# A change to a kernel

A Trainium2 kernel in raw Bass. Each change is traced through the code before it is run; then its result is given, and at the end why.

## The inputs

The reference program's inputs, by name, type and shape:

~~~text
L0_attn_x: float32 [8, 512, 256]
L0_attn_w_aq: float32 [256, 8, 128]
L0_attn_w_ak: float32 [256, 8, 128]
L0_attn_w_av: float32 [256, 8, 128]
L0_attn_w_ao: float32 [8, 128, 256]
L0_ffn_centroids: float32 [8, 256]
L0_ffn_ln_g: float32 [8, 256]
L0_ffn_ln_b: float32 [8, 256]
L0_ffn_w1: float32 [8, 1024, 256]
L0_ffn_b1: float32 [8, 1024]
L0_ffn_w2: float32 [8, 256, 1024]
L0_ffn_b2: float32 [8, 256]
~~~

## The kernel

This version passes the check below. Parts that the changes do not touch are left out, as marked.

~~~python
from contextlib import ExitStack
import concourse.bass as bass
from concourse import mybir
F32 = mybir.dt.float32
F32R = mybir.dt.float32r
BF16 = mybir.dt.bfloat16
I32 = mybir.dt.int32
U32 = mybir.dt.uint32
ACT = mybir.ActivationFunctionType
ALU = mybir.AluOpType
AX = mybir.AxisListType
P = 128
EPS = 1e-5
B, T, D = 8, 512, 256
H, DH = 8, 128
E, F = 8, 1024
NI = T // P
KC = D // P
FC = F // P
NT = B * NI
NS = NT + E - 1
ROW = 2 * D + 4
POFF = [0, 128, 384, 768]
TOFF = [0, 512, 896, 1152]
CAUSAL = NI * (NI + 1) // 2 * P
CHUNK = [(0, 512), (512, 384), (896, 384)]
C_COS, C_SIN = 0, T
C_IOTA = 2 * T
C_TOK = C_IOTA + P
C_ID = C_TOK + NT
C_MASK = C_ID + P
C_LT = C_MASK + P
C_END = C_LT + P
def build(nc, x, w_q, w_k, w_v, w_o, cent_t, ln_g, ln_b, w1_t, b1, w2_t, b2, consts, out, tok_rows):
    ctx = ExitStack()
    with ctx:
        sem = lambda n: ctx.enter_context(nc.semaphore(n))
# ... lines 38 to 40 left out
        def sb(name, shape, dt):
            n = size[dt]
            for s in shape[1:]:
                n *= s
            t = nc.alloc_sbuf_tensor_at(name, shape, dt, offset=place[0])
            place[0] += (n + 31) // 32 * 32
            assert place[0] <= nc.sbuf_usable_end, (name, place[0])
            return t
        onehot = sb("onehot", [P, NT, E], BF16)
        cst = sb("cst", [P, C_END], F32)
        ident = cst[:, C_ID:C_ID + P]
# ... lines 52 to 60 left out
        tile_exp = sb("tile_exp", [P, NS], I32)
# ... lines 62 to 107 left out
        b1_col = sb("b1_col", [P, E, FC], F32)
        g_col = sb("g_col", [P, E, KC], F32)
        b_col = sb("b_col", [P, E, KC], F32)
        w12 = sb("w12", [P, E, KC * F + FC * D], F32)
        row_in = sb("row_in", [P, 6, ROW], F32)
        row_out = sb("row_out", [P, 3, D], F32)
        ht = sb("ht", [P, 2, KC, P], F32)
        h1 = sb("h1", [P, 2, F], F32)
        h1t = sb("h1t", [P, 2, FC, P], F32)
        yb = sb("yb", [P, 2, D], F32)
        ffn_end = place[0]
        place[0] = routing_at
        tot = sb("tot", [P, E, NT], F32)
# ... lines 121 to 138 left out
        bank = [ctx.enter_context(nc.psum_tensor(f"bank{n}", [P, 512], F32)) for n in range(8)]
        PP = bank[0:2]
        SB = bank[2:4]
        PT = bank[4:7]
        OB = bank[7]
        FZ, FH, FT, FY = bank[0], bank[1:3], bank[3:5], bank[5:7]
        s_const = sem("const_loaded")
        s_wraw = sem("w_raw_loaded")
        s_wsmall = sem("w_small_loaded")
# ... lines 148 to 199 left out
        s_ids = sem("slot_tok_written")
        s_idx = sem("slot_tok_made")
        s_texp = sem("tile_exp_made")
        s_fw = sem("ffn_weights_loaded")
        s_gat = [sem(f"row_gathered{k}") for k in range(6)]
        s_sca = [sem(f"row_scattered{k}") for k in range(3)]
        s_passed = sem("wait_passed")
        s_now = sem("tok_now_made")
        s_zt = sem("zt_written")
        s_ht = sem("ht_made")
        s_h1 = sem("h1_written")
        s_h1a = sem("h1_read_by_act")
        s_h1d = sem("h1_read_by_dve")
        s_hT = sem("h1t_written")
        s_hTa = sem("h1t_read_by_act")
        s_hTd = sem("h1t_read_by_dve")
        s_y = sem("y_written")
        s_yb = sem("y_biased")
        s_comb = sem("row_combined")
        PPN = lambda b: 14 + 30 * b
        UN = lambda b: 4 + 16 * b
        obn = lambda b: 11 * b
        def unit_at(b, h):
            k = h if h < 7 else h - 1
            return UN(b) + 2 * k, PPN(b) + 2 * h, (k + 2) % 4
        def has_units(h, last):
            return h < 6 or (h > 6 and not last)
        def split_k(h, last):
            return h != 7 and (h != 8 or not last)
        ROWS = lambda b: 16 + 48 * b
# ... lines 230 to 232 left out
        block = ctx.enter_context(nc.Block())
        def passed(eng):
            eng.sem_inc(s_passed, 1)
        @block.sync
        def _(sp):
            sp.dma_start(cst[:, :], consts).then_inc(s_const, 16)
            sp.dma_start(xa[:, :, :], x_v[0]).then_inc(s_xa, 16)
# ... lines 240 to 249 left out
            def store_rows(b):
                place_b = rows_v[bass.ds(b, 1)].rearrange("o p i r -> (o p) i r")
                sp.wait_ge(s_skip, 1 * (b + 1))
                passed(sp)
                sp.dma_start(place_b[:, :, D:2 * D], x1[:, :, :]).then_inc(s_rows, 16)
                sp.wait_ge(s_z, 1 * (b + 1))
                passed(sp)
                sp.dma_start(place_b[:, :, 0:D], xn[:, :, :]).then_inc(s_rows, 16)
                sp.wait_ge(s_gate, 1 * (b + 1))
                passed(sp)
                sp.dma_start(place_b[:, :, 2 * D:ROW], gates[:, :, :]).then_inc(s_rows, 16)
            def load_xr(b):
                sp.wait_ge(s_ppread, PPN(b) - 6)
                sp.dma_start(xr[:, :, :], x_v[bass.ds(b, 1)].rearrange("o p i d -> (o p) i d")).then_inc(s_xr, 16)
            def load_xa(b):
                sp.wait_ge(s_xh, b)
                sp.dma_start(xa[:, :, :], x_v[bass.ds(b, 1)].rearrange("o p i d -> (o p) i d")).then_inc(s_xa, 16)
            with sp.Fori(1, B - 1) as b:
                load_xa(b + 1)
                load_xr(b)
                store_rows(b - 1)
            load_xr(B - 1)
            store_rows(B - 2)
            def load_expert(e):
                sp.dma_start(w12[:, e, 0:KC * F].rearrange("p (c f) -> p c f", c=KC),
                             w1_t[e].rearrange("(c p) f -> p c f", p=P)).then_inc(s_fw, 16)
                sp.dma_start(w12[:, e, KC * F:KC * F + FC * D].rearrange("p (c d) -> p c d", c=FC),
                             w2_t[e].rearrange("(c p) d -> p c d", p=P)).then_inc(s_fw, 16)
            sp.wait_ge(s_ppdone, PPN(B - 1) + 12)
            for t, src in ((g_col, ln_g), (b_col, ln_b)):
                sp.dma_start(t[:, :, :], src.rearrange("e (c p) -> p e c", p=P),
                             allow_slow_non_contiguous=True).then_inc(s_fw, 16)
            sp.dma_start(b1_col[:, :, :], b1.rearrange("e (c p) -> p e c", p=P),
                         allow_slow_non_contiguous=True).then_inc(s_fw, 16)
            sp.dma_start(b2_all[:, :, :].rearrange("p e d -> p (e d)"),
                         b2.rearrange("e d -> (e d)").rearrange("(o n) -> o n", o=1).broadcast_to([P, E * D])
                         ).then_inc(s_fw, 16)
            for e in range(3):
                load_expert(e)
            sp.wait_ge(s_score, 32 * B)
            load_expert(3)
            sp.wait_ge(s_ptdone, 24 * B)
            load_expert(4)
            sp.wait_ge(s_ppread, PPN(B - 1) + 16)
            load_expert(5)
            load_expert(6)
            load_expert(7)
            store_rows(B - 1)
        FW = 16 * (4 + 2 * E)
        @block.gpsimd
        def _(pool):
            pool.memset(mhalf[:, :], -0.5).then_inc(s_half, 1)
# ... lines 302 to 306 left out
            def power(k, stat, made, done, n):
                pool.wait_ge(stat, n + 1)
                passed(pool)
                pool.tensor_scalar(veps[k][:, :], mv[k][:, :, 1], EPS, None, ALU.add).then_inc(made, 1)
                pool.wait_ge(made, n + 1)
                pool.tensor_tensor(rstd[k][:, :], veps[k][:, :], mhalf[:, :], ALU.pow).then_inc(done, 1)
            def rope_sum(n, g, kind):
                if kind == 0:
                    pool.wait_ge(s_swap, n + 1)
                    pool.tensor_tensor(rope_s[:, 0, :], rope_s[:, 0, :], cst[:, C_SIN:C_SIN + T],
                                       ALU.mult).then_inc(s_qsin, 2)
                    pool.wait_ge(s_qsin, n + 2)
                    pool.wait_ge(s_ppread, g + 1)
                else:
                    pool.wait_ge(s_kprod, n + 2)
                pool.tensor_tensor(rope_c[:, kind, :], rope_c[:, kind, :], rope_s[:, kind, :],
                                   ALU.add).then_inc(s_rope, 1)
            def qk_rest(n, par, kind):
                pool.wait_ge(s_qkh, n + kind + 1)
                pool.tensor_tensor(qkl[:, par, kind, :], rope_c[:, kind, :], qkh[:, par, kind, :].bitcast(F32),
                                   ALU.subtract).then_inc(s_qkl, 1)
            def skip(b):
                pool.wait_ge(s_xn, b + 1)
                pool.tensor_tensor(x1[:, :, :], x1[:, :, :], xn[:, :, :], ALU.add).then_inc(s_skip, 1)
            def batch(b, first=False, last=False):
                for h in range(H + 1):
                    n, g, par = unit_at(b, h)
                    if split_k(h, last):
                        qk_rest(n - 2, (par - 1) % 4, 1)
                    if has_units(h, last):
                        rope_sum(n, g, 0)
                        qk_rest(n, par, 0)
                        rope_sum(n, g, 1)
                    if h == 2 and not last:
                        power(0, s_xmean, s_xveps, s_xrstd, b + 1)
                power(1, s_nstat, s_nveps, s_nrstd, b)
                skip(b)
                power(2, s_zstat, s_zveps, s_zrstd, b)
            power(0, s_xmean, s_xveps, s_xrstd, 0)
            rope_sum(0, 2, 0)
            qk_rest(0, 0, 0)
            rope_sum(0, 2, 1)
# ... lines 349 to 356 left out
            pool.wait_ge(s_rows, ROWS(B))
            pool.wait_ge(s_idx, 1)
            def gather(j, k, again=None):
                if again is not None:
                    pool.wait_ge(s_sca[k % 3], 16 * again)
                pool.tensor_copy(tok_now[:, k % 6:k % 6 + 1], slot_tok[:, bass.ds(j, 1)]).then_inc(s_now, 1)
                pool.wait_ge(s_now, j + 1)
                passed(pool)
# ... lines 365 to 367 left out
            def scatter(j, k):
                pool.wait_ge(s_comb, j + 1)
                passed(pool)
                pool.indirect_dma_start(out_v, bass.IndirectOffsetOnAxis(ap=tok_now[:, k % 6:k % 6 + 1], axis=0),
                                        row_out[:, k % 3, :], None, bounds_check=B * T - 1, oob_is_err=False
                                        ).then_inc(s_sca[k % 3], 16)
# ... lines 374 to 389 left out
        def _(act):
# ... lines 391 to 399 left out
            def xt_head(g):
                for c in range(KC):
                    act.wait_ge(s_ppdone, g + c + 1)
                    act.activation(xth[:, c, :], PP[c][:, :], ACT.Copy).then_inc(s_xth, 1)
            def v_head(g, m):
                act.wait_ge(s_ppdone, g + 1)
                act.activation(vh[:, m // 2, (m % 2) * 512:(m % 2) * 512 + 512], PP[m % 2][:, :],
                               ACT.Copy).then_inc(s_vh, 1)
            def swap(n, g, kind):
                act.wait_ge(s_ppdone, g + kind + 1)
                if not (isinstance(n, int) and n + kind < 2):
                    act.wait_ge(s_rope, n + kind - 1)
                act.activation(rope_s[0:64, kind, :], PP[kind][64:128, :], ACT.Copy)
                act.activation(rope_s[64:128, kind, :], PP[kind][0:64, :], ACT.Copy).then_inc(s_swap, 1)
            def qk_head(n, par, kind):
                act.wait_ge(s_rope, n + kind + 1)
                act.activation(qkh[:, par, kind, :], rope_c[:, kind, :], ACT.Copy).then_inc(s_qkh, 1)
            def exps(b, h, i):
                n = 32 * b + 4 * h + i
                act.wait_ge(s_max, n + 1)
                act.activation(prob[:, h % 2, POFF[i]:POFF[i] + (i + 1) * P], SB[i % 2][:, 0:(i + 1) * P], ACT.Exp,
                               bias=negmax[:, h % 2, i:i + 1], scale=1.0,
                               accum_out=denom[:, h % 2, i:i + 1]).then_inc(s_exp, 1)
            def pt_head(b, h, c):
                act.wait_ge(s_ptdone, 24 * b + 3 * h + c + 1)
                lo, w = CHUNK[c]
                act.activation(pth[:, lo:lo + w], PT[c][:, 0:w], ACT.Copy).then_inc(s_pth, 1)
            def o_out(b, h):
                act.wait_ge(s_obdone, obn(b) + h + 1)
                act.activation(ot[:, h, :], OB[:, :], ACT.Copy).then_inc(s_obread, 1)
            def xn_out(n, c):
                act.wait_ge(s_obdone, n + 1)
                act.activation(xnt[:, c, :], OB[:, :], ACT.Copy).then_inc(s_obread, 1)
            def aff_out(n):
                act.wait_ge(s_obdone, n + 1)
                act.activation(aff[:, :, :], OB[:, 0:NI * E].rearrange("p (i e) -> p i e", i=NI),
                               ACT.Copy).then_inc(s_obread, 1)
            def gate_exp(b):
                act.wait_ge(s_top, b + 1)
                act.activation(ealpha[:, :], top[:, :, 0], ACT.Exp, scale=-1.0).then_inc(s_ea, 1)
            def batch(b, last=False):
                ob = obn(b)
                for h in range(H + 1):
                    n, g, par = unit_at(b, h)
                    unit = has_units(h, last)
                    if h < H:
                        exps(b, h, 0)
                    if h >= 2:
                        o_out(b, h - 2)
                    if h < H:
                        exps(b, h, 1)
                    if split_k(h, last):
                        qk_head(n - 2, (par - 1) % 4, 1)
                    if unit:
                        swap(n, g, 0)
                    if h == 6 and not last:
                        xt_head(g)
                    if h < H:
                        exps(b, h, 2)
                    if h >= 1:
                        for c in range(3):
                            pt_head(b, h - 1, c)
                    if unit:
                        swap(n, g, 1)
                    if unit and h > 0:
                        qk_head(n, par, 0)
                    if h < H:
                        exps(b, h, 3)
                    if h == 0:
                        qk_head(n, par, 0)
                    if h == 3 and not (isinstance(b, int) and b == 0):
                        gate_exp(b - 1)
                o_out(b, H - 1)
                if last:
                    xn_out(ob + 8, 0)
                    xn_out(ob + 9, 1)
                    aff_out(ob + 10)
                else:
                    for m in range(2 * NI):
                        v_head(PPN(b) + 18 + m + (0 if m < 2 else NI), m)
                        if m == 4:
                            xn_out(ob + 8, 0)
                        if m == 5:
                            xn_out(ob + 9, 1)
                        if m == 6:
                            aff_out(ob + 10)
# ... lines 486 to 499 left out
                batch(b)
            batch(B - 1, last=True)
            gate_exp(B - 1)
            def h1_out(j, k):
                act.wait_ge(s_h1, 2 * j + 1)
                act.activation(h1[:, k % 2, 0:512], FH[0][:, :], ACT.Copy).then_inc(s_h1a, 1)
            def h1t_out(j, k, e):
                act.wait_ge(s_hT, 2 * j + 1)
                for c in range(4):
                    ins = act.activation(h1t[:, k % 2, c, :], FT[0][:, c * P:(c + 1) * P], ACT.Relu,
                                         bias=b1_col[:, bass.ds(e, 1), c:c + 1].rearrange("p a b -> p (a b)"),
                                         scale=1.0)
                ins.then_inc(s_hTa, 1)
            act.wait_ge(s_texp, 1)
            act.wait_ge(s_fw, FW)
            def tile(j, k):
                e = act.value_load(tile_exp[0:1, bass.ds(j, 1)], min_val=0, max_val=E - 1)
                h1_out(j, k)
                h1t_out(j, k, e)
            with act.Fori(0, NS // 6) as it:
                for k in range(6):
                    tile(6 * it + k, k)
            for j in range(NS - 3, NS):
                tile(j, j)
        @block.tensor
        def _(pe):
            def mm3(out_ap, lh, ll, rh, rl, start, stop):
                pe.matmul(out_ap, ll, rh, start=start, stop=False)
                pe.matmul(out_ap, lh, rl, start=False, stop=False)
                return pe.matmul(out_ap, lh, rh, start=False, stop=stop)
            def pp_free(g):
                if not (isinstance(g, int) and g < 2):
                    pe.wait_ge(s_ppread, g - 1)
            def xt(b, g):
                pe.wait_ge(s_xh, b + 1)
                for c in range(KC):
                    pp_free(g + c)
                    for i in range(NI):
                        mm = pe.transpose(PP[c][:, i * P:(i + 1) * P], xh[:, i, c * P:(c + 1) * P], ident)
                    mm.then_inc(s_ppdone, 1)
            def unit_project(g, kind, head, new_batch=False):
                if new_batch:
# ... lines 542 to 580 left out
            def ob_free(n):
                if not (isinstance(n, int) and n == 0):
                    pe.wait_ge(s_obread, n)
# ... lines 584 to 602 left out
            def xn_turn(b, n, c):
                if c == 0:
                    pe.wait_ge(s_xn, b + 1)
                ob_free(n)
                for i in range(NI):
                    mm = pe.transpose(OB[:, i * P:(i + 1) * P], xn[:, i, c * P:(c + 1) * P], ident)
                mm.then_inc(s_obdone, 1)
# ... lines 610 to 616 left out
            def batch(b, last=False):
                ob, pp = obn(b), PPN(b)
                for h in range(H + 1):
                    _, g, _ = unit_at(b, h)
                    unit = has_units(h, last)
                    head = h + 2 if h < 6 else h - 7
                    if h < H:
                        score(b, h, 0)
                    if h >= 2:
                        attend(b, h - 2)
                    if h < H:
                        score(b, h, 1)
                    if unit:
                        unit_project(g, 0, head, h == 7)
                    if h == 6 and not last:
                        xt(b + 1, g)
                    if h < H:
                        score(b, h, 2)
                    if h >= 1:
                        for c in range(3):
                            turn_probs(b, h - 1, c)
                    if unit:
                        unit_project(g + 1, 1, head)
                    if h < H:
                        score(b, h, 3)
                if not last:
                    v_project(pp + 18, 0)
                attend(b, H - 1)
                if not last:
                    v_project(pp + 19, 1)
                o0 = pp + (20 if not last else 12)
                for i in range(NI):
                    out_project(b, o0 + i, i)
                if last:
                    xn_turn(b, ob + 8, 0)
                    xn_turn(b, ob + 9, 1)
                    affinity(ob + 10)
                else:
                    for m in range(2, 2 * NI):
                        v_project(pp + 22 + m, m)
                        if m == 4:
                            xn_turn(b, ob + 8, 0)
                        if m == 5:
                            xn_turn(b, ob + 9, 1)
                        if m == 6:
                            affinity(ob + 10)
# ... lines 663 to 679 left out
            pe.matmul(SB[0][:, 0:NT * E], lower_b[:, :], oh, start=True, stop=True)
            pe.matmul(SB[1][:, 0:NT * E], ones_b[:, :], oh, start=True, stop=True).then_inc(s_count, 1)
            for t in range(NT):
                if t % 4 == 0:
# ... lines 684 to 686 left out
                if t % 4 == 3:
                    mm.then_inc(s_routeb, 1)
            def turn_z(j, k, used):
                pe.wait_ge(s_gat[k % 6], 16 * used + 16)
                if not (isinstance(j, int) and j == 0):
                    pe.wait_ge(s_ht, j)
                for c in range(KC):
                    mm = pe.transpose(FZ[:, c * P:(c + 1) * P], row_in[:, k % 6, c * P:(c + 1) * P], ident)
                mm.then_inc(s_zt, 1)
            def up(j, k, e):
                pe.wait_ge(s_ht, j + 1)
                if not (isinstance(j, int) and j == 0):
                    pe.wait_ge(s_h1a, j)
                for half in range(2):
                    if half == 1 and not (isinstance(j, int) and j == 0):
                        pe.wait_ge(s_h1d, j)
                    for c in range(KC):
                        mm = pe.matmul(FH[half][:, :], ht[:, k % 2, c, :],
                                       w12[:, bass.ds(e, 1), c * F + half * 512:c * F + half * 512 + 512
                                           ].rearrange("p o f -> p (o f)"),
                                       start=(c == 0), stop=(c == KC - 1))
                    mm.then_inc(s_h1, 1)
            def turn_h(j, k):
                for half in range(2):
                    if half == 0:
                        pe.wait_ge(s_h1a, j + 1)
                    else:
                        pe.wait_ge(s_h1d, j + 1)
                    if not (isinstance(j, int) and j == 0):
                        pe.wait_ge(s_hTa if half == 0 else s_hTd, j)
                    for c in range(4):
                        mm = pe.transpose(FT[half][:, c * P:(c + 1) * P],
                                          h1[:, k % 2, half * 512 + c * P:half * 512 + (c + 1) * P], ident)
                    mm.then_inc(s_hT, 1)
            def down(j, k, e):
                if not (isinstance(j, int) and j == 0):
                    pe.wait_ge(s_yb, j)
                for c in range(FC):
                    if c == 0:
                        pe.wait_ge(s_hTa, j + 1)
                    if c == 4:
                        pe.wait_ge(s_hTd, j + 1)
                    mm = pe.matmul(FY[k % 2][:, 0:D], h1t[:, k % 2, c, :],
                                   w12[:, bass.ds(e, 1), KC * F + c * D:KC * F + (c + 1) * D
                                       ].rearrange("p o d -> p (o d)"),
                                   start=(c == 0), stop=(c == FC - 1))
                mm.then_inc(s_y, 1)
            pe.wait_ge(s_texp, 1)
            pe.wait_ge(s_fw, FW)
            def expert(j):
                return pe.value_load(tile_exp[0:1, bass.ds(j, 1)], min_val=0, max_val=E - 1)
            e0 = expert(0)
            turn_z(0, 0, 0)
            up(0, 0, e0)
            e1 = expert(1)
            turn_h(0, 0)
            turn_z(1, 1, 0)
            def step(j, k, used, e_j, e_next):
                up(j + 1, k + 1, e_next)
                turn_z(j + 2, k + 2, used)
                down(j, k, e_j)
                e_after = expert(j + 2)
                turn_h(j + 1, k + 1)
                return e_next, e_after
            for j in range(3):
                e0, e1 = step(j, j, (j + 2) // 6, e0, e1)
            with pe.Fori(0, NS // 6 - 1) as it:
                ea, eb = expert(6 * it + 3), expert(6 * it + 4)
                for k in range(6):
                    ea, eb = step(6 * it + 3 + k, 3 + k, it + (k + 5) // 6, ea, eb)
            e0, e1 = expert(NS - 6), expert(NS - 5)
            for j in range(NS - 6, NS - 2):
                e0, e1 = step(j, j, (j + 2) // 6, e0, e1)
            up(NS - 1, NS - 1, e1)
            down(NS - 2, NS - 2, e0)
            turn_h(NS - 1, NS - 1)
            down(NS - 1, NS - 1, e1)
        @block.vector
        def _(dve):
            def norm_stats(k, src, made):
                for i in range(NI):
                    ins = dve.bn_stats(stats[k][:, i, :], src[:, i, :])
                ins.then_inc(made, 1)
            def norm_aggr(k, own, n, made):
                dve.wait_ge(own, n)
                passed(dve)
                for i in range(NI):
                    ins = dve.bn_aggr(mv[k][:, i, :], stats[k][:, i, :])
                ins.then_inc(made, 1)
            def norm_apply(k, dst, src, rdy, n, made):
                dve.wait_ge(rdy, n)
                for i in range(NI):
                    ins = dve.tensor_scalar(dst[:, i, 0:D], src[:, i, :], mv[k][:, i, 0:1], rstd[k][:, i:i + 1],
                                            ALU.subtract, ALU.mult)
                ins.then_inc(made, 1)
            def ln_x_stats(b):
                dve.wait_ge(s_xa, 16 * (b + 1))
                norm_stats(0, xa, s_lnx)
                norm_aggr(0, s_lnx, b + 1, s_xmean)
            def ln_x(b, g):
                if g is not None:
                    dve.wait_ge(s_ppdone, g)
                norm_apply(0, xh, xa, s_xrstd, b + 1, s_xh)
            def xt_rest(b):
                for c in range(KC):
                    dve.wait_ge(s_xth, 2 * b + c + 1)
                    dve.tensor_tensor(xtl[:, c, :], PP[c][:, :], xth[:, c, :].bitcast(F32),
                                      ALU.subtract).then_inc(s_ppread, 1)
            def times_cos(n, kind):
                dve.wait_ge(s_swap, n + kind + 1)
                if not (isinstance(n, int) and n + kind < 2):
                    dve.wait_ge(s_qkl, n + kind - 1)
                dve.tensor_tensor(rope_c[:, kind, :], PP[kind][:, :], cst[:, C_COS:C_COS + T],
                                  ALU.mult).then_inc(s_ppread, 1)
            def k_products(n):
                times_cos(n, 1)
                dve.tensor_tensor(rope_s[:, 1, :], rope_s[:, 1, :], cst[:, C_SIN:C_SIN + T],
                                  ALU.mult).then_inc(s_kprod, 2)
            def v_rest(b, m):
                dve.wait_ge(s_vh, 8 * b + m + 1)
                at = slice((m % 2) * 512, (m % 2) * 512 + 512)
                dve.tensor_tensor(vl[:, m // 2, at], PP[m % 2][:, :], vh[:, m // 2, at].bitcast(F32),
                                  ALU.subtract).then_inc(s_ppread, 1)
            def row_max(b, h, i):
                n = 32 * b + 4 * h + i
                dve.wait_ge(s_score, n + 1)
                dve.tensor_reduce(negmax[:, h % 2, i:i + 1], SB[i % 2][:, 0:(i + 1) * P], AX.X, ALU.max,
                                  negate=True).then_inc(s_max, 1)
# ... lines 815 to 822 left out
            def pt_rest(b, h, c):
                dve.wait_ge(s_pth, 24 * b + 3 * h + c + 1)
                lo, w = CHUNK[c]
                dve.tensor_tensor(ptl[:, lo:lo + w], PT[c][:, 0:w], pth[:, lo:lo + w].bitcast(F32),
                                  ALU.subtract).then_inc(s_ptl, 1)
            def residual(b, g, i):
                if i == 0:
                    dve.wait_ge(s_xr, 16 * (b + 1))
                dve.wait_ge(s_ppdone, g + 1)
                dve.tensor_tensor(x1[:, i, :], PP[i % 2][:, 0:D], xr[:, i, :], ALU.add).then_inc(s_ppread, 1)
# ... lines 833 to 849 left out
            def gate(b):
                dve.wait_ge(s_ea, b + 1)
                dve.tensor_scalar(ealpha1[:, :], ealpha[:, :], 1.0, None, ALU.add).then_inc(s_ea1, 1)
                dve.wait_ge(s_ea1, b + 1)
                dve.reciprocal(gates[:, :, 0], ealpha1[:, :]).then_inc(s_gate, 1)
# ... lines 855 to 864 left out
            def batch(b, first=False, last=False):
                pp = PPN(b)
                for h in range(H + 1):
                    n, g, _ = unit_at(b, h)
                    unit = has_units(h, last)
                    if h < H:
                        row_max(b, h, 0)
                        row_max(b, h, 1)
                    if h >= 1:
                        scale_probs(b, h - 1)
                    if h < H:
                        row_max(b, h, 2)
                    between(b, h, first, last)
                    if unit:
                        times_cos(n, 0)
                    if h == 6 and not last:
                        xt_rest(b + 1)
                    if h >= 1:
                        for c in range(3):
                            pt_rest(b, h - 1, c)
                    if h < H:
                        row_max(b, h, 3)
                    if unit:
                        k_products(n)
                if not last:
                    v_rest(b + 1, 0)
                    v_rest(b + 1, 1)
                if not first:
                    dve.wait_ge(s_rows, ROWS(b))
                o0 = pp + (20 if not last else 12)
                for i in range(NI):
                    residual(b, o0 + i, i)
                    dve.wait_ge(s_ppread, o0 + i + 1)
                    ins = dve.bn_stats(stats[1][:, i, :], x1[:, i, :])
                ins.then_inc(s_lnn, 1)
                norm_aggr(1, s_lnn, b + 1, s_nstat)
                if not last:
                    v_rest(b + 1, 2)
                norm_apply(1, xn, x1, s_nrstd, b + 1, s_xn)
                if not last:
                    v_rest(b + 1, 3)
                    v_rest(b + 1, 4)
                dve.wait_ge(s_xn, b + 1)
                norm_stats(2, xn, s_lnz)
                if not last:
                    v_rest(b + 1, 5)
                norm_aggr(2, s_lnz, b + 1, s_zstat)
                if not last:
                    v_rest(b + 1, 6)
                dve.wait_ge(s_obdone, obn(b) + 10)
                dve.wait_ge(s_skip, b + 1)
                norm_apply(2, xn, xn, s_zrstd, b + 1, s_z)
                if not last:
                    v_rest(b + 1, 7)
# ... lines 919 to 946 left out
            def own(ins):
                rc[0] += 1
                ins.then_inc(s_dve, 1)
                dve.wait_ge(s_dve, rc[0])
# ... lines 951 to 979 left out
            for g in range(NT // 4):
# ... lines 981 to 987 left out
                dve.tensor_tensor(hot_hi[:, k, :], hot_hi[:, k, :],
                                  wide(cst[:, C_TOK + 4 * g:C_TOK + 4 * g + 4], NS), ALU.mult).then_inc(s_route, 1)
            own(dve.tensor_tensor(below[:, :, :],
                                  tiles_cum[:, :].rearrange("p (o e) -> p o e", o=1).broadcast_to([P, NS, E]),
                                  cst[:, C_IOTA:C_IOTA + NS].rearrange("p (j o) -> p j o", o=1).broadcast_to([P, NS, E]),
                                  ALU.is_le))
            own(dve.tensor_reduce(below_n[:, :], below[:, :, :], AX.X, ALU.add))
            dve.tensor_scalar(tile_exp[:, :], below_n[:, :], float(E - 1), None, ALU.min).then_inc(s_texp, 1)
            dve.wait_ge(s_routeb, NT // 4)
            dve.tensor_scalar(slot_tok[:, :], PT[0][:, 0:NS], float(B * T), None, ALU.add).then_inc(s_idx, 1)
            dve.wait_ge(s_texp, 1)
            dve.wait_ge(s_fw, FW)
            def affine(j, k, e):
                dve.wait_ge(s_zt, j + 1)
                for c in range(KC):
                    ins = dve.tensor_scalar(ht[:, k % 2, c, :], FZ[:, c * P:(c + 1) * P],
                                            g_col[:, bass.ds(e, 1), c:c + 1].rearrange("p a b -> p (a b)"),
                                            b_col[:, bass.ds(e, 1), c:c + 1].rearrange("p a b -> p (a b)"),
                                            ALU.mult, ALU.add)
                ins.then_inc(s_ht, 1)
            def h1_out(j, k):
                dve.wait_ge(s_h1, 2 * j + 2)
                dve.tensor_copy(h1[:, k % 2, 512:1024], FH[1][:, :]).then_inc(s_h1d, 1)
            def h1t_out(j, k, e):
                dve.wait_ge(s_hT, 2 * j + 2)
                for c in range(4, 8):
                    ins = dve.tensor_scalar(h1t[:, k % 2, c, :], FT[1][:, (c - 4) * P:(c - 3) * P],
                                            b1_col[:, bass.ds(e, 1), c:c + 1].rearrange("p a b -> p (a b)"), 0.0,
                                            ALU.add, ALU.max)
                ins.then_inc(s_hTd, 1)
            def combine(j, k, e, again):
                dve.wait_ge(s_y, j + 1)
                dve.tensor_tensor(yb[:, k % 2, :], FY[k % 2][:, 0:D],
                                  b2_all[:, bass.ds(e, 1), :].rearrange("p o d -> p (o d)"),
                                  ALU.add).then_inc(s_yb, 1)
                if again is not None:
                    dve.wait_ge(s_sca[k % 3], 16 * again)
                dve.wait_ge(s_yb, j + 1)
                dve.scalar_tensor_tensor(row_out[:, k % 3, :], yb[:, k % 2, :], row_in[:, k % 6, 2 * D:2 * D + 1],
                                         row_in[:, k % 6, D:2 * D], ALU.mult, ALU.add).then_inc(s_comb, 1)
            def expert(j):
                return dve.value_load(tile_exp[0:1, bass.ds(j, 1)], min_val=0, max_val=E - 1)
            e = expert(0)
            affine(0, 0, e)
            h1_out(0, 0)
            h1t_out(0, 0, e)
            affine(1, 1, expert(1))
            def step(j, k, again, left=3):
                if left > 2:
                    e2 = expert(j + 2)
                if left > 1:
                    h1_out(j + 1, k + 1)
                if left > 2:
                    affine(j + 2, k + 2, e2)
                combine(j, k, expert(j), again)
                if left > 1:
                    h1t_out(j + 1, k + 1, expert(j + 1))
            for j in range(3):
                step(j, j, None)
            with dve.Fori(0, NS // 6 - 1) as it:
# ... lines 1048 to 1051 left out
_INS = ["x", "w_q", "w_k", "w_v", "w_o", "cent_t", "ln_g", "ln_b", "w1_t", "b1", "w2_t", "b2", "consts"]
# ... lines 1053 to 1056 left out
    half = DH // 2
# ... lines 1058 to 1070 left out
def kernel(**inputs):
# ... lines 1072 to 1084 left out
    ins = [nc.dram_tensor(k, arrays[k].shape, F32, kind="ExternalInput").ap() for k in _INS]
    out = nc.dram_tensor("out", (B, T, D), F32, kind="ExternalOutput").ap()
    tok_rows = nc.dram_tensor("tok_rows", (B * T + 1, ROW), F32, kind="Internal").ap()
# ... lines 1088 to 1091 left out
~~~

## The check

Each version is built for the chip and then run in the instruction-level simulator with its race detector on. The run must end, and the outputs must be finite and agree with the reference within bounds. A version can fail by a data race, a semaphore race, a deadlock, NaN or inf, wrong values, a read of memory that it has not written, or a refusal by the build. The simulator fills memory that was never written with NaN and refuses most reads of bytes that still belong to an earlier tile.

## Change 1, to the kernel above

~~~diff
--- before.py
+++ after.py
@@ -108,13 +108,14 @@
         b1_col = sb("b1_col", [P, E, FC], F32)
         g_col = sb("g_col", [P, E, KC], F32)
         b_col = sb("b_col", [P, E, KC], F32)
-        w12 = sb("w12", [P, E, KC * F + FC * D], F32)
+        w2s = sb("w2s", [P, E, 2, FC * D], F32R)
+        w1r = sb("w1r", [P, 3, KC * F], F32)
         row_in = sb("row_in", [P, 6, ROW], F32)
         row_out = sb("row_out", [P, 3, D], F32)
         ht = sb("ht", [P, 2, KC, P], F32)
-        h1 = sb("h1", [P, 2, F], F32)
-        h1t = sb("h1t", [P, 2, FC, P], F32)
-        yb = sb("yb", [P, 2, D], F32)
+        hid = sb("hid", [P, FC, P], F32)
+        hidh = sb("hidh", [P, 2, FC, P], F32R)
+        hidl = sb("hidl", [P, 2, FC, P], F32R)
         ffn_end = place[0]
         place[0] = routing_at
         tot = sb("tot", [P, E, NT], F32)
@@ -141,7 +142,7 @@
         SB = bank[2:4]
         PT = bank[4:7]
         OB = bank[7]
-        FZ, FH, FT, FY = bank[0], bank[1:3], bank[3:5], bank[5:7]
+        FZ, FH, FY = bank[0], bank[1:5], bank[5:7]
         s_const = sem("const_loaded")
         s_wraw = sem("w_raw_loaded")
         s_wsmall = sem("w_small_loaded")
@@ -200,7 +201,11 @@
         s_ids = sem("slot_tok_written")
         s_idx = sem("slot_tok_made")
         s_texp = sem("tile_exp_made")
-        s_fw = sem("ffn_weights_loaded")
+        s_fsmall = sem("ffn_vectors_loaded")
+        s_w2 = [sem(f"w2_{e}_loaded") for e in range(E)]
+        s_w2h = sem("w2_head_made")
+        s_w2l = [sem("w2_rest_made_by_pool"), sem("w2_rest_made_by_dve")]
+        s_w1 = [sem(f"w1_loaded{k}") for k in range(3)]
         s_gat = [sem(f"row_gathered{k}") for k in range(6)]
         s_sca = [sem(f"row_scattered{k}") for k in range(3)]
         s_passed = sem("wait_passed")
@@ -208,11 +213,9 @@
         s_zt = sem("zt_written")
         s_ht = sem("ht_made")
         s_h1 = sem("h1_written")
-        s_h1a = sem("h1_read_by_act")
-        s_h1d = sem("h1_read_by_dve")
-        s_hT = sem("h1t_written")
-        s_hTa = sem("h1t_read_by_act")
-        s_hTd = sem("h1t_read_by_dve")
+        s_hid = sem("hidden_made")
+        s_hidh = sem("hidden_head_made")
+        s_hidl = sem("hidden_rest_made")
         s_y = sem("y_written")
         s_yb = sem("y_biased")
         s_comb = sem("row_combined")
@@ -233,6 +236,10 @@
         block = ctx.enter_context(nc.Block())
         def passed(eng):
             eng.sem_inc(s_passed, 1)
+        def w2_rest(eng, which, e):
+            eng.wait_ge(s_w2h, e + 1)
+            eng.tensor_tensor(w2s[:, e, 1, :], w2s[:, e, 1, :].bitcast(F32), w2s[:, e, 0, :].bitcast(F32),
+                              ALU.subtract).then_inc(s_w2l[which], 1)
         @block.sync
         def _(sp):
             sp.dma_start(cst[:, :], consts).then_inc(s_const, 16)
@@ -270,32 +277,43 @@
                 store_rows(b - 1)
             load_xr(B - 1)
             store_rows(B - 2)
-            def load_expert(e):
-                sp.dma_start(w12[:, e, 0:KC * F].rearrange("p (c f) -> p c f", c=KC),
-                             w1_t[e].rearrange("(c p) f -> p c f", p=P)).then_inc(s_fw, 16)
-                sp.dma_start(w12[:, e, KC * F:KC * F + FC * D].rearrange("p (c d) -> p c d", c=FC),
-                             w2_t[e].rearrange("(c p) d -> p c d", p=P)).then_inc(s_fw, 16)
+            def load_w2(e):
+                sp.dma_start(w2s[:, e, 1, :].bitcast(F32).rearrange("p (c d) -> p c d", c=FC),
+                             w2_t[e].rearrange("(c p) d -> p c d", p=P)).then_inc(s_w2[e], 16)
             sp.wait_ge(s_ppdone, PPN(B - 1) + 12)
             for t, src in ((g_col, ln_g), (b_col, ln_b)):
                 sp.dma_start(t[:, :, :], src.rearrange("e (c p) -> p e c", p=P),
-                             allow_slow_non_contiguous=True).then_inc(s_fw, 16)
+                             allow_slow_non_contiguous=True).then_inc(s_fsmall, 16)
             sp.dma_start(b1_col[:, :, :], b1.rearrange("e (c p) -> p e c", p=P),
-                         allow_slow_non_contiguous=True).then_inc(s_fw, 16)
+                         allow_slow_non_contiguous=True).then_inc(s_fsmall, 16)
             sp.dma_start(b2_all[:, :, :].rearrange("p e d -> p (e d)"),
                          b2.rearrange("e d -> (e d)").rearrange("(o n) -> o n", o=1).broadcast_to([P, E * D])
-                         ).then_inc(s_fw, 16)
+                         ).then_inc(s_fsmall, 16)
             for e in range(3):
-                load_expert(e)
+                load_w2(e)
             sp.wait_ge(s_score, 32 * B)
-            load_expert(3)
+            load_w2(3)
             sp.wait_ge(s_ptdone, 24 * B)
-            load_expert(4)
+            load_w2(4)
             sp.wait_ge(s_ppread, PPN(B - 1) + 16)
-            load_expert(5)
-            load_expert(6)
-            load_expert(7)
+            load_w2(5)
+            load_w2(6)
+            load_w2(7)
             store_rows(B - 1)
-        FW = 16 * (4 + 2 * E)
+            sp.wait_ge(s_texp, 1)
+            sp.wait_ge(s_idx, 1)
+            def load_w1(j, k, wait):
+                e = sp.value_load(tile_exp[0:1, bass.ds(j, 1)], min_val=0, max_val=E - 1)
+                if wait is not None:
+                    sp.wait_ge(s_h1, wait)
+                    passed(sp)
+                sp.dma_start(w1r[:, k % 3, :].rearrange("p (c f) -> p c f", c=KC),
+                             w1_t[bass.ds(e, 1)].rearrange("o (c p) f -> (o p) c f", p=P)).then_inc(s_w1[k % 3], 16)
+            for j in range(3):
+                load_w1(j, j, None)
+            with sp.Fori(1, NS // 3) as it:
+                for k in range(3):
+                    load_w1(3 * it + k, k, 6 * it + 2 * k - 4)
         @block.gpsimd
         def _(pool):
             pool.memset(mhalf[:, :], -0.5).then_inc(s_half, 1)
@@ -339,9 +357,15 @@
                         rope_sum(n, g, 1)
                     if h == 2 and not last:
                         power(0, s_xmean, s_xveps, s_xrstd, b + 1)
+                if last:
+                    w2_rest(pool, 0, 0)
+                    w2_rest(pool, 0, 1)
                 power(1, s_nstat, s_nveps, s_nrstd, b)
                 skip(b)
                 power(2, s_zstat, s_zveps, s_zrstd, b)
+                if last:
+                    for e in range(2, 5):
+                        w2_rest(pool, 0, e)
             power(0, s_xmean, s_xveps, s_xrstd, 0)
             rope_sum(0, 2, 0)
             qk_rest(0, 0, 0)
@@ -437,6 +461,9 @@
             def gate_exp(b):
                 act.wait_ge(s_top, b + 1)
                 act.activation(ealpha[:, :], top[:, :, 0], ACT.Exp, scale=-1.0).then_inc(s_ea, 1)
+            def w2_head(e):
+                act.wait_ge(s_w2[e], 16)
+                act.activation(w2s[:, e, 0, :], w2s[:, e, 1, :].bitcast(F32), ACT.Copy).then_inc(s_w2h, 1)
             def batch(b, last=False):
                 ob = obn(b)
                 for h in range(H + 1):
@@ -471,6 +498,8 @@
                         gate_exp(b - 1)
                 o_out(b, H - 1)
                 if last:
+                    for e in range(3):
+                        w2_head(e)
                     xn_out(ob + 8, 0)
                     xn_out(ob + 9, 1)
                     aff_out(ob + 10)
@@ -500,26 +529,32 @@
                 batch(b)
             batch(B - 1, last=True)
             gate_exp(B - 1)
-            def h1_out(j, k):
-                act.wait_ge(s_h1, 2 * j + 1)
-                act.activation(h1[:, k % 2, 0:512], FH[0][:, :], ACT.Copy).then_inc(s_h1a, 1)
-            def h1t_out(j, k, e):
-                act.wait_ge(s_hT, 2 * j + 1)
-                for c in range(4):
-                    ins = act.activation(h1t[:, k % 2, c, :], FT[0][:, c * P:(c + 1) * P], ACT.Relu,
-                                         bias=b1_col[:, bass.ds(e, 1), c:c + 1].rearrange("p a b -> p (a b)"),
-                                         scale=1.0)
-                ins.then_inc(s_hTa, 1)
+            for e in range(3, E):
+                w2_head(e)
             act.wait_ge(s_texp, 1)
-            act.wait_ge(s_fw, FW)
+            act.wait_ge(s_fsmall, 64)
             def tile(j, k):
                 e = act.value_load(tile_exp[0:1, bass.ds(j, 1)], min_val=0, max_val=E - 1)
-                h1_out(j, k)
-                h1t_out(j, k, e)
-            with act.Fori(0, NS // 6) as it:
+                for half in range(2):
+                    act.wait_ge(s_h1, 2 * j + half + 1)
+                    if not (isinstance(j, int) and j == 0):
+                        act.wait_ge(s_hidl, 2 * j - 1 + half)
+                    for c in range(4 * half, 4 * half + 4):
+                        ins = act.activation(hid[:, c, :], FH[2 * (k % 2) + half][:, (c % 4) * P:(c % 4 + 1) * P],
+                                             ACT.Relu, scale=1.0,
+                                             bias=b1_col[:, bass.ds(e, 1), c:c + 1].rearrange("p a b -> p (a b)"))
+                    ins.then_inc(s_hid, 1)
+                for half in range(2):
+                    act.wait_ge(s_hid, 2 * j + half + 1)
+                    act.activation(hidh[:, k % 2, 4 * half:4 * half + 4, :], hid[:, 4 * half:4 * half + 4, :],
+                                   ACT.Copy).then_inc(s_hidh, 1)
+            tile(0, 0)
+            tile(1, 1)
+            tile(2, 2)
+            with act.Fori(0, NS // 6 - 1) as it:
                 for k in range(6):
-                    tile(6 * it + k, k)
-            for j in range(NS - 3, NS):
+                    tile(6 * it + 3 + k, 3 + k)
+            for j in range(NS - 6, NS):
                 tile(j, j)
         @block.tensor
         def _(pe):
@@ -693,74 +728,55 @@
                 for c in range(KC):
                     mm = pe.transpose(FZ[:, c * P:(c + 1) * P], row_in[:, k % 6, c * P:(c + 1) * P], ident)
                 mm.then_inc(s_zt, 1)
-            def up(j, k, e):
+            def up(j, k, used):
                 pe.wait_ge(s_ht, j + 1)
-                if not (isinstance(j, int) and j == 0):
-                    pe.wait_ge(s_h1a, j)
+                pe.wait_ge(s_w1[k % 3], 16 * used + 16)
                 for half in range(2):
-                    if half == 1 and not (isinstance(j, int) and j == 0):
-                        pe.wait_ge(s_h1d, j)
-                    for c in range(KC):
-                        mm = pe.matmul(FH[half][:, :], ht[:, k % 2, c, :],
-                                       w12[:, bass.ds(e, 1), c * F + half * 512:c * F + half * 512 + 512
-                                           ].rearrange("p o f -> p (o f)"),
-                                       start=(c == 0), stop=(c == KC - 1))
+                    if not (isinstance(j, int) and j < 2):
+                        pe.wait_ge(s_hid, 2 * j - 3 + half)
+                    for c4 in range(4):
+                        for c in range(KC):
+                            at = c * F + (4 * half + c4) * P
+                            mm = pe.matmul(FH[2 * (k % 2) + half][:, c4 * P:(c4 + 1) * P], w1r[:, k % 3, at:at + P],
+                                           ht[:, k % 2, c, :], start=(c == 0), stop=(c == KC - 1))
                     mm.then_inc(s_h1, 1)
-            def turn_h(j, k):
-                for half in range(2):
-                    if half == 0:
-                        pe.wait_ge(s_h1a, j + 1)
-                    else:
-                        pe.wait_ge(s_h1d, j + 1)
-                    if not (isinstance(j, int) and j == 0):
-                        pe.wait_ge(s_hTa if half == 0 else s_hTd, j)
-                    for c in range(4):
-                        mm = pe.transpose(FT[half][:, c * P:(c + 1) * P],
-                                          h1[:, k % 2, half * 512 + c * P:half * 512 + (c + 1) * P], ident)
-                    mm.then_inc(s_hT, 1)
             def down(j, k, e):
-                if not (isinstance(j, int) and j == 0):
-                    pe.wait_ge(s_yb, j)
+                if not (isinstance(j, int) and j < 2):
+                    pe.wait_ge(s_yb, j - 1)
                 for c in range(FC):
-                    if c == 0:
-                        pe.wait_ge(s_hTa, j + 1)
-                    if c == 4:
-                        pe.wait_ge(s_hTd, j + 1)
-                    mm = pe.matmul(FY[k % 2][:, 0:D], h1t[:, k % 2, c, :],
-                                   w12[:, bass.ds(e, 1), KC * F + c * D:KC * F + (c + 1) * D
-                                       ].rearrange("p o d -> p (o d)"),
-                                   start=(c == 0), stop=(c == FC - 1))
+                    if c % 4 == 0:
+                        pe.wait_ge(s_hidl, 2 * j + 1 + c // 4)
+                    w2h, w2l = (w2s[:, bass.ds(e, 1), part, c * D:(c + 1) * D].rearrange("p o d -> p (o d)")
+                                for part in range(2))
+                    mm = mm3(FY[k % 2][:, 0:D], hidh[:, k % 2, c, :], hidl[:, k % 2, c, :], w2h, w2l,
+                             c == 0, c == FC - 1)
                 mm.then_inc(s_y, 1)
             pe.wait_ge(s_texp, 1)
-            pe.wait_ge(s_fw, FW)
             def expert(j):
                 return pe.value_load(tile_exp[0:1, bass.ds(j, 1)], min_val=0, max_val=E - 1)
             e0 = expert(0)
             turn_z(0, 0, 0)
-            up(0, 0, e0)
-            e1 = expert(1)
-            turn_h(0, 0)
+            up(0, 0, 0)
             turn_z(1, 1, 0)
-            def step(j, k, used, e_j, e_next):
-                up(j + 1, k + 1, e_next)
+            pe.wait_ge(s_w2l[0], 5)
+            pe.wait_ge(s_w2l[1], 3)
+            def step(j, k, used, used1, e_j):
+                up(j + 1, k + 1, used1)
                 turn_z(j + 2, k + 2, used)
                 down(j, k, e_j)
-                e_after = expert(j + 2)
-                turn_h(j + 1, k + 1)
-                return e_next, e_after
+                return expert(j + 1)
             for j in range(3):
-                e0, e1 = step(j, j, (j + 2) // 6, e0, e1)
+                e0 = step(j, j, (j + 2) // 6, (j + 1) // 3, e0)
             with pe.Fori(0, NS // 6 - 1) as it:
-                ea, eb = expert(6 * it + 3), expert(6 * it + 4)
+                e0 = expert(6 * it + 3)
                 for k in range(6):
-                    ea, eb = step(6 * it + 3 + k, 3 + k, it + (k + 5) // 6, ea, eb)
-            e0, e1 = expert(NS - 6), expert(NS - 5)
+                    e0 = step(6 * it + 3 + k, 3 + k, it + (k + 5) // 6, 2 * it + (k + 4) // 3, e0)
+            e0 = expert(NS - 6)
             for j in range(NS - 6, NS - 2):
-                e0, e1 = step(j, j, (j + 2) // 6, e0, e1)
-            up(NS - 1, NS - 1, e1)
+                e0 = step(j, j, (j + 2) // 6, (j + 1) // 3, e0)
+            up(NS - 1, NS - 1, (NS - 1) // 3)
             down(NS - 2, NS - 2, e0)
-            turn_h(NS - 1, NS - 1)
-            down(NS - 1, NS - 1, e1)
+            down(NS - 1, NS - 1, expert(NS - 1))
         @block.vector
         def _(dve):
             def norm_stats(k, src, made):
@@ -995,8 +1011,10 @@
             dve.tensor_scalar(tile_exp[:, :], below_n[:, :], float(E - 1), None, ALU.min).then_inc(s_texp, 1)
             dve.wait_ge(s_routeb, NT // 4)
             dve.tensor_scalar(slot_tok[:, :], PT[0][:, 0:NS], float(B * T), None, ALU.add).then_inc(s_idx, 1)
+            for e in range(5, E):
+                w2_rest(dve, 1, e)
             dve.wait_ge(s_texp, 1)
-            dve.wait_ge(s_fw, FW)
+            dve.wait_ge(s_fsmall, 64)
             def affine(j, k, e):
                 dve.wait_ge(s_zt, j + 1)
                 for c in range(KC):
@@ -1005,43 +1023,33 @@
                                             b_col[:, bass.ds(e, 1), c:c + 1].rearrange("p a b -> p (a b)"),
                                             ALU.mult, ALU.add)
                 ins.then_inc(s_ht, 1)
-            def h1_out(j, k):
-                dve.wait_ge(s_h1, 2 * j + 2)
-                dve.tensor_copy(h1[:, k % 2, 512:1024], FH[1][:, :]).then_inc(s_h1d, 1)
-            def h1t_out(j, k, e):
-                dve.wait_ge(s_hT, 2 * j + 2)
-                for c in range(4, 8):
-                    ins = dve.tensor_scalar(h1t[:, k % 2, c, :], FT[1][:, (c - 4) * P:(c - 3) * P],
-                                            b1_col[:, bass.ds(e, 1), c:c + 1].rearrange("p a b -> p (a b)"), 0.0,
-                                            ALU.add, ALU.max)
-                ins.then_inc(s_hTd, 1)
+            def hidden_rest(j, k):
+                for half in range(2):
+                    dve.wait_ge(s_hidh, 2 * j + half + 1)
+                    at = slice(4 * half, 4 * half + 4)
+                    dve.tensor_tensor(hidl[:, k % 2, at, :], hid[:, at, :], hidh[:, k % 2, at, :].bitcast(F32),
+                                      ALU.subtract).then_inc(s_hidl, 1)
             def combine(j, k, e, again):
                 dve.wait_ge(s_y, j + 1)
-                dve.tensor_tensor(yb[:, k % 2, :], FY[k % 2][:, 0:D],
+                dve.tensor_tensor(row_in[:, k % 6, 0:D], FY[k % 2][:, 0:D],
                                   b2_all[:, bass.ds(e, 1), :].rearrange("p o d -> p (o d)"),
                                   ALU.add).then_inc(s_yb, 1)
                 if again is not None:
                     dve.wait_ge(s_sca[k % 3], 16 * again)
                 dve.wait_ge(s_yb, j + 1)
-                dve.scalar_tensor_tensor(row_out[:, k % 3, :], yb[:, k % 2, :], row_in[:, k % 6, 2 * D:2 * D + 1],
+                dve.scalar_tensor_tensor(row_out[:, k % 3, :], row_in[:, k % 6, 0:D], row_in[:, k % 6, 2 * D:2 * D + 1],
                                          row_in[:, k % 6, D:2 * D], ALU.mult, ALU.add).then_inc(s_comb, 1)
             def expert(j):
                 return dve.value_load(tile_exp[0:1, bass.ds(j, 1)], min_val=0, max_val=E - 1)
-            e = expert(0)
-            affine(0, 0, e)
-            h1_out(0, 0)
-            h1t_out(0, 0, e)
+            affine(0, 0, expert(0))
             affine(1, 1, expert(1))
+            hidden_rest(0, 0)
             def step(j, k, again, left=3):
                 if left > 2:
-                    e2 = expert(j + 2)
+                    affine(j + 2, k + 2, expert(j + 2))
                 if left > 1:
-                    h1_out(j + 1, k + 1)
-                if left > 2:
-                    affine(j + 2, k + 2, e2)
+                    hidden_rest(j + 1, k + 1)
                 combine(j, k, expert(j), again)
-                if left > 1:
-                    h1t_out(j + 1, k + 1, expert(j + 1))
             for j in range(3):
                 step(j, j, None)
             with dve.Fori(0, NS // 6 - 1) as it:
~~~

### Trace

**1. The hunks in order.**
- SBUF: `w12`, `h1`, `h1t` and `yb` go; `w2s`, `w1r`, `hid`, `hidh` and `hidl` come.
- PSUM: `FZ` = bank 0, `FH` = banks 1-4, `FY` = banks 5-6; `FT` goes.
- Semaphores: `s_fw` is replaced by `s_fsmall`, `s_w2[8]`, `s_w2h`, `s_w2l[2]` and `s_w1[3]`. The `s_h1a/h1d/hT/hTa/hTd` group is replaced by `s_hid`, `s_hidh` and `s_hidl`.
- SP: loads w2 early, and streams w1 per tile into three slots.
- Pool: `w2_rest` for experts 0-4. ACT: `w2_head` for 0-7, then ReLU and head per tile. DVE: `w2_rest` for 5-7, then `hidden_rest`.
- PE: `up` writes transposed hidden values, `turn_h` goes, and `down` uses `mm3`.
- DVE `combine` writes the biased sum into `row_in[:, k % 6, 0:D]`.

**2. Space.** Per partition the new FFN area is 384 (`b1_col`, `g_col`, `b_col`) + 131072 + 24576 + 12384 + 3072 + 2048 + 4096 + 8192 + 8192 = 194016 bytes. The old one was 384 + 131072 + 12384 + 3072 + 2048 + 8192 + 8192 + 2048 = 167392. Growth is 26624. The Trainium skill's SBUF page gives about 208 KiB usable, 212992 bytes. `cst` takes 1568 × 4 = 6272 and `onehot` 512. `b2_all`, if also in front, takes 8192. That makes 208992, leaving about 4000 for small arrays. The start of the FFN area is left out, so the total stays tight and unproved.

**3. Does w2 overwrite live attention data?** One expert of `w12` was 4096 × 4 = 16384 bytes; one of `w2s` is 2 × 2048 × 4 = 16384. Expert e keeps its byte range, and the SP waits before each load are kept. ACT writes part 0 only after `act.wait_ge(s_w2[e], 16)`, so it inherits those waits. Closed.

**4. w2 split.** ACT's `s_w2h` counts 1..8 in expert order. `w2_rest` waits e + 1, so the overwrite of part 1 follows ACT's read. Pool gives 5 increments and DVE 3, matching `pe.wait_ge(s_w2l[0], 5)` and `pe.wait_ge(s_w2l[1], 3)`. The heads reach PE transitively through these. Input and output of the in-place subtraction have the same pattern. The outputs are F32R and every operand is in SBUF, legal for Pool. The DMA fills an F32 view with no cast, and the rounded value is written before PE reads.

**5. Can the preparation stall?** ACT's heads 0-2 wait for loads after `s_ppdone` at PPN(7) + 12, reached by six pairs of projections. Pool's experts 2-4 come after `power(2...)`, so gating can finish and ACT can reach `w2_head(3)`. SP's loads 5-7 wait for residuals (PPN + 16), which need only older row stores. DVE's 5-7 come after `s_texp` and `s_idx` increments. No cycle.

**6. w1 slots.** NS = 39. SP loads 0, 1, 2, then `Fori(1, 13)` covers j = 3..38. At it = 1, k = 0 the wait is `s_h1` ≥ 2, both halves of up(0). At j = 38 (it = 12, k = 2) it is 72 = 2·35 + 2. PE waits 16·used + 16: j = 3 gives 32; in the loop `2 * it + (k + 4) // 3` equals (6it + 4 + k)//3; j = 38 gives 208 = 13·16. One semaphore serves each slot and the next DMA follows its consumer. Closed. The DRAM view merges a size-one dimension with p, legal as in `load_xa`.

**7. Up and its banks.** `w1r` chunk [128 d, 128 f] as stationary and `ht` [128 d, 128 tokens] as moving give f on partitions, so `b1_col` is a valid bias. Four groups share a bank in sequence, each finished before the next start flag, so clearing bits harms no open sum. up(j) waits `s_hid` 2j−3+half, exactly ACT's read of tile j−2 (j = 2: 1, 2; j = 38: 73, 74). Bank 4 was `PT[0]`; its `slot_tok` read is earlier on DVE than the `s_ht` increments. DVE's `s_idx` instruction also waits `s_routeb`.

**8. Hidden buffers.** ACT for tile j waits `s_hidl` 2j−1+half, DVE's read of that half in tile j−1. Could `hidh[k % 2]` be overwritten during down(j−2)? up(j) is issued after down(j−2); the skill's TensorE page says matmuls complete in program order, and ACT has waited for up(j)'s `s_h1`. DVE's `hidl` follows through `s_hidh`. Closed. down(j) waits `s_hidl` 2j+1 and 2j+2, both correct.

**9. Other reuse.** affine(j+2) waits `s_zt` j+3, from a transpose after up(j+1), so `ht` of tile j is free. down(j) waits `s_yb` j−1, freeing the `FY` bank of j−2. `combine` overwrites the z part of `row_in` after `s_y` j+1, later than turn_z(j) on PE; `s_comb` precedes scatter. The gather's reuse lines are partly left out, but its printed scatter wait also covers this write.

**10. Order over tiles.** step(0): up(1), turn_z(2), down(0); DVE has hidden_rest(0) before step(0), then affine(2), hidden_rest(1), combine(0). Each wait has an earlier producer. A middle trip, it = 0, k = 0: j = 3, up(4) used1 = 1, slot 1, turn_z(5) used 0. Last: steps 33-36, up(38), down(37), down(38). ACT covers 0-2, 3-32, 33-38. No deadlock appears. The `mm3` pairing of low·high, high·low, high·high is right.

**11. The first w1 loads.** They wait `s_texp` and `s_idx` but not `s_rows`, though `store_rows(B - 1)` has only issued DMAs reading `x1`, `xn` and `gates`. The DMA page says two DMAs through one engine are unordered. `w1r` starts where `row_in` did, and that was first written after Pool's `s_rows` wait. Do `x1` or `xn` lie under `w1r`? By step 2 their 8192 bytes barely fit in front, and experts 5-7 load before they are stored, so they lie outside `w2s`. They may be under `w1r`, or higher. The placement is left out, as is any DVE routing wait on `s_rows`. Left open, a real risk of a race.

**12. Weighing.** Every printed count, bank and slot closes. Two open matters remain: space, and `w1r` against the last row stores. The second is the riskiest new access; the printed waits `sp.wait_ge(s_texp, 1)` and `sp.wait_ge(s_idx, 1)` close it for routing data, and for the stores the hidden placement or a hidden wait may. Nothing printed shows an overlap, so the forecast is a pass with limited confidence, a data race next.

Verdict before the run: it passes the check (chance of passing: 60 in 100).

### Result

The version passed the check.

## Why change 1 passed

A near version failed with a data race:

~~~text
RaceCondition: Single-core race (core 0)
WRITE(yb_120) without proper synchronization with prior op READ(yb_120) which is DVE instruction #1527, but this WRITE is only synchronized with DVE instructions through #1526.
[cut]
~~~

From that version to this one:

~~~diff
--- before.py
+++ after.py
@@ -117,5 +117,4 @@
         hidh = sb("hidh", [P, 2, FC, P], F32R)
         hidl = sb("hidl", [P, 2, FC, P], F32R)
-        yb = sb("yb", [P, D], F32)
         ffn_end = place[0]
         place[0] = routing_at
@@ -1033,5 +1032,5 @@
             def combine(j, k, e, again):
                 dve.wait_ge(s_y, j + 1)
-                dve.tensor_tensor(yb[:, :], FY[k % 2][:, 0:D],
+                dve.tensor_tensor(row_in[:, k % 6, 0:D], FY[k % 2][:, 0:D],
                                   b2_all[:, bass.ds(e, 1), :].rearrange("p o d -> p (o d)"),
                                   ALU.add).then_inc(s_yb, 1)
@@ -1039,5 +1038,5 @@
                     dve.wait_ge(s_sca[k % 3], 16 * again)
                 dve.wait_ge(s_yb, j + 1)
-                dve.scalar_tensor_tensor(row_out[:, k % 3, :], yb[:, :], row_in[:, k % 6, 2 * D:2 * D + 1],
+                dve.scalar_tensor_tensor(row_out[:, k % 3, :], row_in[:, k % 6, 0:D], row_in[:, k % 6, 2 * D:2 * D + 1],
                                          row_in[:, k % 6, D:2 * D], ALU.mult, ALU.add).then_inc(s_comb, 1)
             def expert(j):
~~~

The easiest place to break was the scratch for the biased sum. The near version had one `yb` of `[P, D]`, rewritten for every tile. `dve.wait_ge(s_yb, j + 1)` orders the add before its reader, but the reader signals only `s_comb`. On the first tiles, nothing DVE waits for before the next add follows that read: `s_y` for tile 1 needs `s_hidl` 4, made before `combine(0)`. This fits "only synchronized with DVE instructions through #1526": the message calls #1527 a read of `yb`, and only the `scalar_tensor_tensor` reads `yb`, so #1527 is that reader; #1526 is likely the add before it. The rule comes from the message: a rewrite must be ordered after the earlier read, even on one engine.

Here the add writes `row_in[:, k % 6, 0:D]`, so consecutive adds use different slots. DVE next writes a slot six tiles later; by then the next tile's `s_yb` wait, on an increment behind the reader, has passed. Before the add, `dve.wait_ge(s_y, j + 1)` follows `turn_z(j)` on PE, so the z columns are dead. Afterwards the printed chain is `s_comb`, scatter, then `pool.wait_ge(s_sca[k % 3], 16 * again)` before a gather; the gather DMA and its calls are left out. The kernel before the change was protected by `yb[:, k % 2, :]` and that same next-tile wait. The near version was not run on a chip.

The trace in hindsight. The forecast was right. Step 9 decided it in part: it found the z columns dead, but did not ask whether one tile's add could overtake the previous tile's read, which the near version shows is the sharp risk. Step 11 is false in "their 8192 bytes barely fit in front": step 2 leaves about 4000 bytes. The other counts recompute correctly, among them 194016, 167392, waits 2 and 72, and 208. The pass settles the space doubt, and the detector reported no race between `w1r` and the last row stores; it does not show whether placement or a hidden wait is the reason. Steps 2, 9 and 11 rested partly on left-out lines.

To carry over. When a scratch buffer loses its second copy or moves into dead columns, find the wait that orders its last read before the next write, on the same engine too, and check that the old contents have been read.
